# A change to a kernel

A Trainium2 kernel in Tile. Each change is traced through the code before it is run; then its result is given, and at the end why.

## The inputs

The reference program's inputs, by name, type and shape:

~~~text
x: float32 [2, 128, 256]
ctx_1024: float32 [2, 2048, 128]
mask_BxS2_bf1: bool [2, 2048]
L0_xattn_Wq: float32 [256, 2048]
L0_xattn_Wk: float32 [128, 1024]
L0_xattn_Wv: float32 [128, 1024]
L0_xattn_Wo: float32 [2048, 256]
L0_attn_W_in: float32 [256, 512]
L0_attn_conv_w: float32 [256, 256, 4]
L0_attn_conv_b: float32 [256]
L0_attn_W_x: float32 [256, 160]
L0_attn_W_dt: float32 [128, 256]
L0_attn_b_dt: float32 [256]
L0_attn_A_log: float32 [256, 16]
L0_attn_D: float32 [256]
L0_attn_W_out: float32 [256, 256]
L0_ffn_w1: float32 [1024, 256]
L0_ffn_w2: float32 [256, 1024]
L1_xattn_Wq: float32 [256, 256]
L1_xattn_bq: float32 [256]
L1_xattn_Wk: float32 [128, 256]
L1_xattn_bk: float32 [256]
L1_xattn_Wv: float32 [128, 256]
L1_xattn_bv: float32 [256]
L1_xattn_Wkv_dca: float32 [128, 512]
L1_xattn_bkv_dca: float32 [512]
L1_xattn_qn_w: float32 [16]
L1_xattn_qn_b: float32 [16]
L1_xattn_kn_w: float32 [16]
L1_xattn_kn_b: float32 [16]
L1_xattn_kn_dca_w: float32 [16]
L1_xattn_kn_dca_b: float32 [16]
L1_xattn_Wo: float32 [256, 256]
L1_xattn_bo: float32 [256]
L1_attn_qkv: float32 [256, 768]
L1_attn_o_proj: float32 [256, 256]
L1_attn_gamma: float32 [256]
L1_attn_beta: float32 [256]
L1_ffn_gate_W_packed: int32 [2048, 128]
L1_ffn_gate_scales: float32 [2048, 8]
L1_ffn_up_W_packed: int32 [2048, 128]
L1_ffn_up_scales: float32 [2048, 8]
L1_ffn_down_W_packed: int32 [256, 1024]
L1_ffn_down_scales: float32 [256, 64]
L2_xattn_Wq: float32 [256, 2048]
L2_xattn_Wk: float32 [128, 1024]
L2_xattn_Wv: float32 [128, 1024]
L2_xattn_Wo: float32 [2048, 256]
L2_attn_q_w: float32 [256, 256]
L2_attn_q_b: float32 [256]
L2_attn_k_w: float32 [256, 256]
L2_attn_k_b: float32 [256]
L2_attn_v_w: float32 [256, 256]
L2_attn_v_b: float32 [256]
L2_attn_o_w: float32 [256, 256]
L2_attn_o_b: float32 [256]
L2_attn_q_norm_gamma: float32 [16]
L2_attn_q_norm_beta: float32 [16]
L2_attn_k_norm_gamma: float32 [16]
L2_attn_k_norm_beta: float32 [16]
L2_ffn_norm_w: float32 [256]
L2_ffn_router_w: float32 [32, 256]
L2_ffn_w1: float32 [32, 256, 256]
L2_ffn_w2: float32 [32, 128, 256]
L2_ffn_sg: float32 [256, 256]
L2_ffn_su: float32 [256, 256]
L2_ffn_sd: float32 [256, 256]
L3_xattn_Wq: float32 [256, 2048]
L3_xattn_Wk: float32 [128, 1024]
L3_xattn_Wv: float32 [128, 1024]
L3_xattn_Wo: float32 [2048, 256]
L3_attn_in_proj_w: float32 [1288, 256]
L3_attn_out_proj_w: float32 [256, 512]
L3_attn_D: float32 [8]
L3_attn_dt_bias: float32 [8]
L3_attn_A_log: float32 [8]
L3_attn_bnorm_w: float32 [128]
L3_attn_cnorm_w: float32 [128]
L3_attn_ln_w: float32 [256]
L3_attn_ln_b: float32 [256]
L3_ffn_gate_w: float32 [8, 256]
L3_ffn_w13: float32 [8, 512, 256]
L3_ffn_w2: float32 [8, 256, 256]
L3_ffn_sw1: float32 [256, 256]
L3_ffn_sw2: float32 [256, 256]
L3_ffn_sw3: float32 [256, 256]
L3_ffn_expert_bias: float32 [8]
~~~

## The kernel

This version passes the check below. Parts that the changes do not touch are left out, as marked.

~~~python
import math
from contextlib import ExitStack
import numpy as np
import concourse.bass as bass
import concourse.tile as tile
from concourse import mybir
from concourse.masks import make_identity
F32 = mybir.dt.float32
F16 = mybir.dt.float16
BF16 = mybir.dt.bfloat16
I32 = mybir.dt.int32
U8 = mybir.dt.uint8
FP8 = mybir.dt.float8e4
AF = mybir.ActivationFunctionType
ALU = mybir.AluOpType
AX = mybir.AxisListType
P = 128
B = 2
T = 128
D = 256
S = 2048
NCH = 16
NEG = -1e30
RND = 1.5 * 2.0**23
SIZE = {F32: 4, I32: 4, mybir.dt.uint32: 4, F16: 2, BF16: 2, U8: 1}
XSLOTS = ((64, 8), (1024, 3))
SLOTS = ((64, 56), (512, 10), (1024, 11), (2048, 10), (4096, 13))
NE, NP, NT = 5, 2, 6
LAG, FREE = 4, 15
HI = (1, 1)
OS = 1
EXC = 0
HPX, HPB, HPS = 0, 0, 0
XS, XV, BG = 2, 2, 3
MXW = "xattn2"
PACE = {}
FPP, BTP = 1, 0
BGS = (("ctx1", "bit", "x1", "sa", "fp4", "mx"),)
MC = (1, 1, 1, 1)
def bc(ap, axis, n):
    ap = ap.unsqueeze(axis)
    shape = list(ap.shape)
    shape[axis] = n
    return ap.to_broadcast(shape)
class Net:
    def __init__(self, tc, ctx, I):
        self.tc, self.nc, self.I = tc, tc.nc, I
        nc = self.nc
        self.c = ctx.enter_context(tc.tile_pool(name="cst", bufs=1))
        self.s = ctx.enter_context(tc.tile_pool(name="wrk", bufs=1))
        self.pp = ctx.enter_context(tc.tile_pool(name="psm", bufs=1, space=bass.MemoryType.PSUM))
        self.dr = ctx.enter_context(tc.tile_pool(name="drm", bufs=1, space=bass.MemoryType.DRAM))
        self.n = 0
        self.cx, self.kv, self.streams, self.done, self.busy = {}, {}, {}, set(), False
        self.idf = self.const("idf", [P, P], F32)
        make_identity(nc, self.idf)
        self.idb = self.const("idb", [P, P], BF16)
        nc.vector.tensor_copy(self.idb, self.idf)
        self.idh = self.const("idh", [P, P], F16)
        nc.vector.tensor_copy(self.idh, self.idf)
        self.ident = {F32: self.idf, BF16: self.idb, F16: self.idh}
        self.ones = self.const("ones", [P, P], F32)
        nc.gpsimd.memset(self.ones, 1.0)
        self.b14 = self.const("b14", [P, 1], F32)
        nc.gpsimd.memset(self.b14, 10.0 * math.log(2.0))
        self.oneb = self.const("oneb", [P, P], BF16)
        nc.gpsimd.memset(self.oneb, 1.0)
        self.iota = self.const("iota", [P, 32], F32)
        nc.gpsimd.iota(self.iota, [[1, 32]], base=0, channel_multiplier=0, allow_small_or_imprecise_dtypes=True)
        self.bmask = self.const("bmask", [P, 8], F32)
        nc.gpsimd.memset(self.bmask, 1.0)
        nc.gpsimd.affine_select(out=self.bmask, in_=self.bmask, compare_op=ALU.is_ge, fill=0.0, base=0,
                                pattern=[[-16, 8]], channel_multiplier=1)
        nc.gpsimd.affine_select(out=self.bmask, in_=self.bmask, compare_op=ALU.is_ge, fill=0.0, base=15,
                                pattern=[[16, 8]], channel_multiplier=-1)
        self.up = self.const("up", [P, P], F32)
        self.low = self.const("low", [P, P], F32)
        self.cmask = self.const("cmask", [P, P], F32)
        for m, base, step, cm, on, off in ((self.up, 0, 1, -1, 1.0, 0.0), (self.low, -1, -1, 1, 1.0, 0.0),
                                           (self.cmask, 0, -1, 1, 0.0, NEG)):
            nc.gpsimd.memset(m, on)
            nc.gpsimd.affine_select(out=m, in_=m, compare_op=ALU.is_ge, fill=off, base=base, pattern=[[step, P]],
                                    channel_multiplier=cm)
        self.fold = self.const("fold", [P, 64], F32)
        nc.vector.tensor_tensor(self.fold, self.idf[:, :64], self.idf[:, 64:], ALU.add)
    def name(self, s):
        self.n += 1
        return f"{s}_{self.n}"
    def const(self, tag, shape, dt):
        return self.c.tile(shape, dt, tag=tag, name=tag)
    def t(self, tag, shape, dt=F32, bufs=1):
        n = SIZE[dt]
        for k in shape[1:]:
            n *= k
        if self.th[3]:
            size, num = next((s, k) for s, k in XSLOTS if n <= s)
            return self.s.tile([P] + list(shape[1:]), dt, tag=f"x{size}", name=self.name(tag), bufs=num)[: shape[0]]
        size, num = next((s, k) for s, k in SLOTS if n <= s)
        return self.s.tile([P] + list(shape[1:]), dt, tag=f"s{size}", name=self.name(tag), bufs=num)[: shape[0]]
    def x_tile(self, b):
        return self.c.tile([P, D], F32, tag=f"x{b}", name=self.name("x"), bufs=2)
    def ps(self, shape=(P, 512), dt=F32):
        tag, k = (("xs", XS), ("bg", BG))[self.th[2]]
        return self.pp.tile(list(shape), dt, tag=tag, name=self.name(tag), bufs=k)
    def acc(self, shape):
        tag, k = (("xv", XV), ("bav", 1))[self.th[2]]
        return self.pp.tile(list(shape), F32, tag=tag, name=self.name(tag), bufs=k)
    def mm(self, out, lhsT, rhs, start, stop):
        self.nc.tensor.matmul(out, lhsT, rhs, start=start, stop=stop)
    def mm3(self, out, lh, ll, rh, rl, start, stop):
        self.mm(out, lh, rh, start, False)
        self.mm(out, lh, rl, False, False)
        self.mm(out, ll, rh, False, stop)
    def tr(self, out, in_):
        n = in_.shape[0]
        self.nc.tensor.transpose(out, in_, self.ident[in_.dtype][:n, :n])
    def split(self, src, hi, lo, scale=None, hi_eng="act", lo_eng="dve"):
        nc = self.nc
        if hi_eng == "act":
            if scale is None:
                nc.scalar.copy(hi, src)
            else:
                nc.scalar.mul(hi, src, scale)
        elif scale is None:
            nc.vector.tensor_copy(hi, src)
        else:
            nc.vector.tensor_scalar(hi, src, scale, None, ALU.mult)
        if scale is not None:
            nc.vector.scalar_tensor_tensor(lo, src, scale, hi, ALU.mult, ALU.subtract)
        elif lo_eng == "pool":
            nc.gpsimd.tensor_tensor(lo, src, hi, ALU.subtract)
        else:
            nc.vector.tensor_tensor(lo, src, hi, ALU.subtract)
    def load(self, tag, name, shape, dt=F32, bufs=1, src=None):
        t = self.t(tag, shape, dt, bufs)
        self.nc.sync.dma_start(t, self.I[name] if src is None else src)
        return t
    def rstd(self, out, var, eps, scale=1.0, tag="rs"):
        nc = self.nc
        n, p = var.shape[-1], var.shape[0]
        h = self.t(f"{tag}h{n}", [P, n], bufs=2)[:p]
        t = self.t(f"{tag}t{n}", [P, n], bufs=2)[:p]
        r = self.t(f"{tag}r{n}", [P, n], bufs=2)[:p]
        nc.vector.tensor_scalar(h, var, 0.5 * scale, 0.5 * eps, ALU.mult, ALU.add)
        ti, ri = t.bitcast(I32), r.bitcast(I32)
        nc.vector.tensor_scalar(ti, h.bitcast(I32), 1, None, ALU.arith_shift_right)
        nc.vector.tensor_scalar(ri, ti, -1.0, float(0x5F3759DF - (1 << 22) - (1 << 31)), ALU.mult, ALU.add)
        for k in range(3):
            if n == 1:
                nc.vector.scalar_tensor_tensor(t, r, h, r, ALU.mult, ALU.mult)
            else:
                nc.vector.tensor_tensor(t, r, r, ALU.mult)
                nc.vector.tensor_tensor(t, t, h, ALU.mult)
            nc.vector.scalar_tensor_tensor(out if k == 2 else r, t, 1.5, r, ALU.subtract, ALU.mult)
    def ln(self, out, x, b, eps=1e-5):
        nc = self.nc
        st = self.t("lnst", [P, 6])
        mv = self.t("lnmv", [P, 2])
        r = self.t("lnr", [P, 1])
        nc.vector.bn_stats(st, x)
        nc.vector.bn_aggr(mv, st)
        self.rstd(r, mv[:, 1:2], eps)
        nc.vector.tensor_scalar(out, x, mv[:, 0:1], r, ALU.subtract, ALU.mult)
    def xnorm(self, x, b):
        xn = self.t("xn", [P, D], bufs=2)
        self.ln(xn, x, b)
        return xn
    def transT(self, src, b, n=2):
        ps = self.ps([P, n, T])
        for k in range(n):
            self.tr(ps[:, k], src[:, k * P : (k + 1) * P])
        return ps
    def xT32(self, xn, b):
        ps = self.transT(xn, b)
        o = self.t("xT", [P, 2, T], bufs=2)
        self.nc.scalar.copy(o, ps)
        return o
    def xT16(self, xn, b):
        ps = self.transT(xn, b)
        h = self.t("xTh", [P, 2, T], F16, bufs=2)
        l = self.t("xTl", [P, 2, T], F16, bufs=2)
        self.split(ps, h, l)
        return h, l
    def prep_ctx(self, b):
        nc = self.nc
        idx = self.t("idx", [P, NCH])
        nc.gpsimd.iota(idx, [[1, NCH]], base=0, channel_multiplier=NCH, allow_small_or_imprecise_dtypes=True)
        I = self.I
        m8 = self.load("m8", "", [P, NCH], U8, src=I["maskN"][b])
        cn = [self.load("cn", "", [P, 8, P], src=I["ctxN"][b][:, 8 * k : 8 * k + 8]) for k in range(2)]
        hs = [slice(1024 * k, 1024 * k + 1024) for k in range(2)]
        mr = [self.load("mr", "", [P, 1024], U8, src=I["maskR"][b : b + 1, h].to_broadcast([P, 1024])) for h in hs]
        cT = [self.load("cT", "", [P, 1024], src=I["ctxT"][b][:, h]) for h in hs]
        mf = self.t("mf", [P, NCH])
        nc.vector.tensor_copy(mf, m8)
        key = self.t("key", [P, NCH])
        nc.vector.memset(key, 1e6)
        nc.vector.copy_predicated(key, m8, idx)
        mn = self.t("mn", [P, 1])
        nc.vector.tensor_reduce(mn, key, AX.X, ALU.min)
        ps = self.ps()
        self.tr(ps[:1, :P], mn)
        m1 = self.t("m1", [1, 1])
        nc.vector.tensor_reduce(m1, ps[:1, :P], AX.X, ALU.min)
        self.mm(ps[:, 256:257], self.ones[:1, :], m1, True, True)
        oh = self.t("oh", [P, NCH])
        nc.vector.tensor_scalar(oh, idx, ps[:, 256:257], None, ALU.is_equal)
        pr = self.ps()
        for j in range(NCH):
            self.mm(pr[:, 0:1], cn[j // 8][:, j % 8], oh[:, j : j + 1], j == 0, j == NCH - 1)
        row = self.t("row", [P, 1])
        nc.vector.tensor_copy(row, pr[:, 0:1])
        h = self.const(f"cTh{b}", [P, S], F16)
        l = self.const(f"cTl{b}", [P, S], F16)
        ah = self.const(f"cah{b}", [P, NCH, P + 1], F16)
        al = self.const(f"cal{b}", [P, NCH, P], F16)
        for k in range(2):
            cs = self.t("cs", [P, 1024])
            nc.vector.tensor_copy(cs, row.to_broadcast([P, 1024]))
            nc.vector.copy_predicated(cs, mr[k], cT[k])
            self.split(cs, h[:, hs[k]], l[:, hs[k]], lo_eng="pool")
        yield 8
        for k in range(2):
            js = slice(8 * k, 8 * k + 8)
            nc.vector.tensor_tensor(cn[k], cn[k], bc(mf[:, js], 2, P), ALU.mult)
            self.split(cn[k], ah[:, js, :P], al[:, js], lo_eng="pool")
        nc.vector.tensor_copy(ah[:, :, P], mf)
        self.cx[b] = h, l, ah, al
        self.done.add(f"ctx{b}")
        yield 4
    def wait(self, key):
        while key not in self.done:
            yield 1
    def xattn(self, b, x, L):
        nc = self.nc
        cTh, cTl, cah, cal = self.cx[b]
        I = self.I
        xT = self.xT32(self.xnorm(x, b), b)
        sc = 1.0 / math.sqrt(128.0)
        st = [dict() for _ in range(8)]
        hd = [dict() for _ in range(16)]
        xt = lambda tag, sh, dt=F32, k=1: self.s.tile(sh, dt, tag=tag, name=self.name(tag), bufs=k)
        ya = xt("xya", [P, D], F32, 2)
        def wload(g):
            s = st[g]
            s["wq"] = xt("xwq", [P, 2, D], F32, 2)
            nc.sync.dma_start(s["wq"], I[f"{L}_Wq"][:, :, g * D : (g + 1) * D])
            s["wk"] = xt("xwk", [P, P], F32, 2)
            nc.sync.dma_start(s["wk"], I[f"{L}_WkT"][:, g])
        def wload2(g):
            s = st[g]
            s["wv"] = xt("xwv", [P, P], F32, 2)
            nc.sync.dma_start(s["wv"], I[f"{L}_Wv"][:, g])
            s["wo"] = xt("xwo", [P, 2, D], F32, 2)
            nc.sync.dma_start(s["wo"], I[f"{L}_Wo"][:, 2 * g : 2 * g + 2])
        def qproj(g):
            s = st[g]
            wq = s.pop("wq")
            xg = self.pp.tile([P, 2 * T], F32, tag="xv", name=self.name("xv"), bufs=XV)
            for i in range(2):
                for c in range(2):
                    self.mm(xg[:, i * T : (i + 1) * T], wq[:, c, i * P : (i + 1) * P], xT[:, c], c == 0, c == 1)
            s["q32"] = xt("xq", [P, 2 * T], F32, 2)
            nc.scalar.copy(s["q32"], xg)
        def qk(g):
            s = st[g]
            xg = self.pp.tile([P, 2 * T], F32, tag="xv", name=self.name("xv"), bufs=XV)
            self.mm(xg, s.pop("wk"), s.pop("q32"), True, True)
            qh = xt("xqh", [P, 2 * T], F16, 2)
            ql = xt("xql", [P, 2 * T], F16, 2)
            self.split(xg, qh, ql)
            s["q"] = qh, ql
        def scores(h, k):
            qh, ql = (z[:, (h % 2) * T : (h % 2 + 1) * T] for z in st[h // 2]["q"])
            if k == 0:
                hd[h]["mx"] = xt("xmx", [P, 4], F32, 3)
            S_ = hd[h]["S", k] = xt("xE", [P, 1024], F32, NE)
            for a in range(2):
                pt = self.ps()
                r = slice(1024 * k + 512 * a, 1024 * k + 512 * a + 512)
                self.mm3(pt, qh, ql, cTh[:, r], cTl[:, r], True, True)
                nc.vector.tensor_scalar(S_[:, 512 * a : 512 * a + 512], pt, 1.0, -3e38, ALU.mult, ALU.max,
                                        accum_out=hd[h]["mx"][:, 2 * k + a : 2 * k + a + 1])
        def expo(h, k):
            if k == 0:
                m = xt("xm", [P, 2], F32, 3)
                nc.vector.tensor_reduce(m[:, :1], hd[h]["mx"], AX.X, ALU.max)
                nc.vector.tensor_scalar(m[:, 1:], m[:, :1], -sc, 10.0 * math.log(2.0), ALU.mult, ALU.add)
                hd[h]["m"] = m
            ex = hd[h].pop(("S", k))
            nc.scalar.activation(ex, ex, AF.Exp, bias=hd[h]["m"][:, 1:], scale=sc)
            hl = xt("xP", [P, 2, 1024], F16, NP)
            self.split(ex, hl[:, 0], hl[:, 1], hi_eng="act" if HI[k] else "dve", lo_eng="pool")
            pT = hd[h][k] = xt("xPT", [P, 16, T], F16, NT)
            nc.sync.dma_start(pT, hl.rearrange("p a s -> p (a s)"), transpose=True)
        def av(h, k):
            pT = hd[h].pop(k)
            if k == 0:
                hd[h]["pa"] = self.pp.tile([P, P + 1], F32, tag="xv", name=self.name("xv"), bufs=XV)
            pa = hd[h]["pa"]
            for j in range(8):
                c = 8 * k + j
                self.mm(pa, pT[:, j], cah[:, c], c == 0, False)
                self.mm(pa[:, :P], pT[:, j], cal[:, c], False, False)
                self.mm(pa, pT[:, 8 + j], cah[:, c], False, c == NCH - 1)
            if k == 0:
                return
            rs = xt("xrs", [P, 1], F32, 2)
            nc.vector.tensor_scalar(rs, pa[:, P:], 1e-30, None, ALU.max)
            nc.vector.reciprocal(rs, rs)
            if h % 2 == 0:
                st[h // 2]["o"] = xt("xo", [P, 2, P], F32, 2)
            nc.scalar.mul(st[h // 2]["o"][:, h % 2], pa[:, :P], rs)
        def otr(g):
            o = st[g].pop("o")
            xg = self.pp.tile([P, 2 * T], F32, tag="xv", name=self.name("xv"), bufs=XV)
            for i in range(2):
                self.tr(xg[:, i * T : (i + 1) * T], o[:, i])
            st[g]["oc"] = xt("xoc", [P, 2 * T], F32, 1)
            nc.scalar.copy(st[g]["oc"], xg)
        def vproj(g):
            xg = self.pp.tile([P, 2 * T], F32, tag="xv", name=self.name("xv"), bufs=XV)
            self.mm(xg, st[g].pop("wv"), st[g].pop("oc"), True, True)
            st[g]["OT"] = xt("xOT", [P, 2 * T], F32, 1)
            nc.scalar.copy(st[g]["OT"], xg)
        def oproj(g):
            OT, wo = st[g].pop("OT"), st[g].pop("wo")
            xg = self.pp.tile([P, D], F32, tag="xv", name=self.name("xv"), bufs=XV)
            for i in range(2):
                self.mm(xg, OT[:, i * T : (i + 1) * T], wo[:, i], i == 0, i == 1)
            out = self.x_tile(b) if g == 7 else ya
            nc.vector.tensor_tensor(out, xg, ya if g else x, ALU.add)
            return out
        ok = lambda h: 0 <= h < 16
        for g in range(2):
            wload(g)
        qproj(0)
        qk(0)
        yield 5
        for h in range(16 + LAG + 4):
            e = h - LAG
            if h % 2 == 0 and ok(h):
                if ok(h + 4):
                    wload(h // 2 + 2)
# ... lines 345 to 347 left out
            if ok(h - 1):
                expo(h - 1, 0)
            if ok(h) and ok(h + 2 - h % 2):
                (qk if h % 2 else qproj)(h // 2 + 1)
            if ok(e):
                av(e, 0)
            yield 3.3
            if e % 2 == 0 and ok(e - 2):
                otr(e // 2 - 1)
            if e % 2 and ok(e - 3):
                vproj((e - 3) // 2)
            if e % 2 == 0 and ok(e - 4):
                xo = oproj(e // 2 - 2)
            if ok(h):
# ... lines 362 to 366 left out
            if h == FREE:
                self.busy = False
                self.done.add("first")
            yield 3.3
        yield 2
        return xo
    def softplus(self, out, z, tag):
        nc = self.nc
        sh = list(z.shape)
        e, s, s2, p = (self.t(f"{tag}{k}", sh) for k in range(4))
        nc.vector.scalar_tensor_tensor(e, z, -1.0, z, ALU.mult, ALU.max)
        nc.scalar.activation(e, e, AF.Exp, scale=-1.0)
# ... lines 379 to 388 left out
    def mamba(self, b, x):
        nc = self.nc
        t = lambda tag, sh, dt=F32: self.t(f"ma_{tag}", sh, dt)
        I = self.I
        vec = self.load("ma_vec", "L0a_vec", [P, 2, 19])
# ... lines 394 to 399 left out
        A = t("A", [P, 2, 16])
# ... lines 401 to 418 left out
        sr = t("sr", [P, 2, T])
        th = t("th", [P, 2, T])
        nc.scalar.activation(th, ps[:, 2:4], AF.Tanh, scale=0.5)
        nc.vector.scalar_tensor_tensor(sr, th, 1.0, ps[:, 2:4], ALU.add, ALU.mult)
        yield 4
        pc = self.ps([P, 2, T])
        for o in range(2):
            for c in range(2):
                for k in range(4):
                    self.mm(pc[:, o], conv[c][:, k, o * P : (o + 1) * P], xcp[:, c, k : k + T],
                            c == 0 and k == 0, c == 1 and k == 3)
        xs = t("xs", [P, 2, T])
        nc.vector.tensor_tensor(xs, pc, bc(cb, 2, T), ALU.add)
# ... lines 432 to 459 left out
        def bcast(tag, n0):
            o = t(tag, [P, 8, T])
            for a in (0, 4):
                pb = self.ps([P, 4, T])
                for k in range(4):
                    n = n0 + a + k
                    self.mm(pb[:, k], sel[:, n : n + 1].to_broadcast([64, P]), bch, True, True)
                nc.scalar.copy(o[:, a : a + 4], pb)
            return o
        f = lambda a: a.rearrange("p n t -> p (n t)")
        py = self.acc([P, 2, T])
        self.mm(py, self.idf, Du, True, False)
        for half in range(2):
            n0 = 8 * half
            Bn = bcast("Bn", n0)
            Cn = bcast("Cn", 16 + n0)
            for o in range(2):
# ... lines 477 to 484 left out
                nc.vector.tensor_tensor_scan(f(hB), f(dA), f(hB), 0.0, ALU.mult, ALU.add)
                (nc.gpsimd if MC[2 * half + o] else nc.vector).tensor_tensor(hB, hB, Cn, ALU.mult)
                for n in range(8):
                    self.mm(py[:, o], self.idf, hB[:, n], False, half + o == 2 and n == 7)
                yield 5
        y = t("y", [P, 2, T])
        nc.vector.scalar_tensor_tensor(y, py, 0.5, sr, ALU.mult, ALU.mult)
        po = self.ps([P, D])
        for c in range(2):
            self.mm(po, y[:, c], Wout[:, c], c == 0, False)
        for c in range(2):
            self.mm(po[:, c * P : (c + 1) * P], xs[:, c], self.idf, False, c == 1)
        xo = self.x_tile(b)
        nc.vector.tensor_tensor(xo, po, x, ALU.add)
        yield 3
        return xo
    def prep_bit(self):
        nc = self.nc
        w = {}
        for i, (k, q, n) in enumerate((("w1", 2, 1024), ("w2", 8, D))):
# ... lines 505 to 518 left out
            for z in range(2):
                if BTP:
                    nc.gpsimd.tensor_scalar(hf[z], hf[z], sc, RND, ALU.mult, ALU.add)
                    nc.gpsimd.tensor_scalar(hf[z], hf[z], -RND, 1.0, ALU.add, ALU.mult)
                    nc.gpsimd.tensor_scalar(qf[:, 1024 * z : 1024 * z + 1024], hf[z], 1.0, -1.0, ALU.min, ALU.max)
                else:
                    nc.vector.tensor_scalar(hf[z], hf[z], sc, RND, ALU.mult, ALU.add)
                    nc.vector.tensor_scalar(hf[z], hf[z], RND - 1.0, RND + 1.0, ALU.max, ALU.min)
# ... lines 527 to 576 left out
        py = self.ps([P, D])
# ... lines 578 to 584 left out
    def gelu2(self, out, h, h2):
        nc = self.nc
        nc.vector.tensor_scalar(h2, h2, 0.044715, 1.0, ALU.mult, ALU.add)
        nc.vector.tensor_tensor(h2, h2, h, ALU.mult)
        nc.scalar.activation(h2, h2, AF.Tanh, scale=0.7978845608028654)
        nc.vector.scalar_tensor_tensor(out, h2, 1.0, h, ALU.add, ALU.mult)
    def center(self, w, n):
        nc = self.nc
        p = w.shape[0]
        g = w.rearrange("p (h d) -> p h d", d=16)
        m = self.t("ctr", [P, n], bufs=2)[:p]
        nc.vector.tensor_reduce(m, g, AX.X, ALU.add)
        nc.vector.tensor_scalar(m, m, 1.0 / 16, None, ALU.mult)
        nc.vector.tensor_tensor(g, g, bc(m, 2, 16), ALU.subtract)
    def ln16(self, k, g, bt, tag):
        nc = self.nc
        p = k.shape[0]
        k3 = k.rearrange("p (h d) -> p h d", d=16)
        sq = self.t(f"{tag}sq", [P, D])[:p]
        nc.scalar.activation(sq, k, AF.Square)
        v = self.t(f"{tag}v", [P, 16])[:p]
        nc.vector.tensor_reduce(v, sq.rearrange("p (h d) -> p h d", d=16), AX.X, ALU.add)
        self.rstd(v, v, 1e-6, 1.0 / 16)
        nc.vector.tensor_tensor(k3, k3, bc(v, 2, 16), ALU.mult)
        nc.vector.tensor_tensor(k3, k3, bc(g[:p], 1, 16), ALU.mult)
        nc.vector.tensor_tensor(k3, k3, bc(bt[:p], 1, 16), ALU.add)
    def prep_x1(self):
        nc = self.nc
        I = self.I
# ... lines 614 to 621 left out
        self.xw = self.dr.tile([P, 3, D], F32, tag="x1w", name="x1w")
        for b in range(B):
            KS = self.dr.tile([8, P, S], F16, tag=f"x1k{b}", name=f"x1k{b}")
            VS = self.dr.tile([8, P, NCH, 34], F32, tag=f"x1v{b}", name=f"x1v{b}")
            DS = self.dr.tile([P, 2, 2, 8, 16], F32, tag=f"x1d{b}", name=f"x1d{b}")
            KR = KS.rearrange("r (i k e) s -> k (r i) e s", i=2, k=4)
            nc.sync.dma_start(KR[3], I["ones16"].to_broadcast([16, 16, S]))
            V = [self.t("x1_V", [P, 4, 4, 34]) for _ in range(2)]
            for v in V:
                nc.vector.memset(v.rearrange("p r j (i e) -> p (r j i) e", e=17)[:, :, 16:17], 1.0)
            for a in range(4):
# ... lines 633 to 636 left out
                K = self.t("x1_K", [P, 4, D])
# ... lines 638 to 690 left out
            KD = self.t("x1_KD", [P, 2, 2, 8, 16])
# ... lines 692 to 702 left out
    def prep_sa(self):
        nc = self.nc
        self.sw = self.dr.tile([2, P, 3, D], F32, tag="saw", name="saw")
        for i, k in enumerate("qk"):
            w = self.t("sa_w", [P, 3, D])
            nc.sync.dma_start(w[:, :2], self.I[f"L2a_{k}"])
            nc.sync.dma_start(w[:, 2], self.I["L2a_vec"][:, D * i : D * i + D].to_broadcast([P, D]))
            self.center(w.rearrange("p c d -> p (c d)"), 48)
            nc.sync.dma_start(self.sw[i], w)
            yield 4
        self.done.add("sa")
    def x1(self, b, x):
        nc = self.nc
        I = self.I
        M = P - 1
        t = lambda tag, sh, dt=F32: self.t(f"x1_{tag}", sh, dt)
        Wo = self.load("x1_Wo", "L1x_Wo", [P, 2, D])
        vec = t("vec", [P, 608])
# ... lines 721 to 730 left out
        KD = self.load("x1_KD", "", [P, 2, 2, 8, 16], src=DSd)
        KD, VD = KD[:, 0], KD[:, 1]
# ... lines 733 to 741 left out
        nc.vector.tensor_tensor(qa, q3, bc(w["kb"], 1, 16), ALU.mult)
        nc.vector.tensor_reduce(qb, qa, AX.X, ALU.add)
        nc.vector.tensor_tensor(qa, q3, bc(w["kw"], 1, 16), ALU.mult)
        QS = t("QS", [P, 16, 64], F16)
# ... lines 746 to 751 left out
        QB = t("QB", [P, 8, 2, T], F16)
# ... lines 753 to 755 left out
        def stackq(r0, n):
            pt = self.ps([P, n, T], F16)
            for r in range(n):
                self.tr(pt[:, r], QS[:, 2 * (r0 + r) : 2 * (r0 + r) + 2].rearrange("p a e -> p (a e)"))
            nc.vector.tensor_copy(QB[0:64, r0 : r0 + n, 0], pt[0:64])
            nc.scalar.copy(QB[64:128, r0 : r0 + n, 1], pt[64:128])
# ... lines 762 to 788 left out
        V = {}
        def maxima(r, a):
            if a == 0:
                ks[r] = t("KS", [P, NCH, P], F16)
                nc.sync.dma_start(ks[r].rearrange("p j s -> p (j s)"), KSd[r])
            i, a = divmod(a, 4)
            pt = self.ps([P, 4, P])
            self.mm(pt[:, :, :M], QB[:, r, i], ks[r][:, 4 * a : 4 * a + 4, :M], True, True)
            nc.vector.tensor_reduce(mx[:, 2 * r + i, a : a + 1], pt[:, :, :M], AX.XY, ALU.max)
        def setmax(r):
            h = slice(2 * r, 2 * r + 2)
            nc.vector.tensor_reduce(m[:, h], mx[:, h], AX.X, ALU.max, negate=True)
            nc.vector.tensor_copy(QS[:, h, 50], m[:, h])
            nc.vector.tensor_tensor(QS[:, h, 51], m[:, h], QS[:, h, 50], ALU.subtract)
            stackq(r, 1)
        OT = []
        def weigh(r, a):
# ... lines 806 to 817 left out
            for k in range(2):
                for i in range(2):
                    g = 32 * (2 * k + i)
                    o = 34 * (2 * a + k) + 17 * i
                    nc.tensor.matmul(pa[g : g + 32, r % 4], V[r][:M, o : o + 32], e[:M, k, i],
                                     start=(a == 0), stop=(a == 7), tile_position=(0, g))
            if r % 4 == 3 and a == 7:
                o = t("OT", [P, 4, T])
                nc.scalar.copy(o, pa)
# ... lines 827 to 848 left out
        py = self.ps([P, D])
# ... lines 850 to 856 left out
    def causal(self, b, x):
        nc = self.nc
        t = lambda tag, sh, dt=F32: self.t(f"ca_{tag}", sh, dt)
        qkv = [self.load("ca_qkv", "", [P, 768], src=self.I["L1a_qkv"][:, c]) for c in range(2)]
        wo = self.load("ca_o", "L1a_o", [P, 2, D])
# ... lines 862 to 903 left out
        py = self.ps([P, D])
# ... lines 905 to 910 left out
    def dequant(self, W, c, a, sc, q):
# ... lines 912 to 920 left out
        for z in range(q):
            if FPP:
                nc.scalar.mul(w[:, z], f[:, z, :2], 4096.0)
                nc.gpsimd.tensor_tensor(w[:, z], w[:, z], s3[:, z], ALU.mult)
            else:
                nc.vector.scalar_tensor_tensor(w[:, z], f[:, z, :2], 4096.0, s3[:, z], ALU.mult, ALU.mult)
        w = w.rearrange("p q e n -> p (q e n)")
# ... lines 928 to 930 left out
    def prep_fp4(self):
        nc = self.nc
        I = self.I
        self.fw = {k: self.dr.tile([4, P, 2, 2, 512], F16, tag=f"fw_{k}", name=f"fw_{k}") for k in "gud"}
        for blk in range(4):
            for k in "gud":
# ... lines 937 to 939 left out
                for g in range(8):
                    if k == "d":
                        src = I["L1f_ds"].rearrange("(q g) n -> g q n", g=8)[g : g + 1, 2 * blk : 2 * blk + 2]
                        nc.sync.dma_start(sc.rearrange("p (q n) -> p q n", q=2)[16 * g : 16 * g + 16],
                                          src.to_broadcast([16, 2, D]))
                    else:
                        nc.sync.dma_start(sc[16 * g : 16 * g + 16], I[f"L1f_{k}s"][g : g + 1, r].to_broadcast([16, 512]))
                a = self.t("fp_a", [P, 512], I32)
                W = self.t("fp_W", [P, 2, 2, 512], F16)
                self.dequant(W, c, a, sc, 2 if k == "d" else 1)
                nc.sync.dma_start(self.fw[k][blk], W)
                yield 6
        self.done.add("fp4")
    def fp4ffn(self, b, x):
# ... lines 954 to 963 left out
        py = self.acc([P, D])
        for n in range(0, 16, 4):
            W = {k: self.load("fp_W", "", [P, 2, 2, 512], F16, src=self.fw[k][n // 4]) for k in "gud"}
# ... lines 967 to 993 left out
    def selfattn(self, b, x):
        nc = self.nc
        t = lambda tag, sh, dt=F32: self.t(f"sa_{tag}", sh, dt)
        w = {k: self.load(f"sa_{k}", f"L2a_{k}", [P, 2, D]) for k in "vo"}
        vec = t("vec", [P, 576])
# ... lines 999 to 1024 left out
        KB = [t("KB", [P, 8, T]) for _ in range(2)]
        for hf in range(2):
            nc.vector.tensor_tensor(KB[hf], bc(pk[:, hf], 1, 8), bc(self.bmask, 2, T), ALU.mult)
        E = []
# ... lines 1029 to 1058 left out
        py = self.ps([P, D])
# ... lines 1060 to 1066 left out
    def swiglu(self, ps, n, wts, b, tag):
        nc = self.nc
        th = self.t(f"{tag}th", [P, n, P], bufs=2)
        a = self.t(f"{tag}a", [P, n, P], bufs=2)
        nc.scalar.activation(th, ps[:, :, :P], AF.Tanh, scale=0.5)
        nc.vector.scalar_tensor_tensor(a, th, 1.0, ps[:, :, :P], ALU.add, ALU.mult)
        if wts is None:
            nc.vector.scalar_tensor_tensor(a, a, 0.5, ps[:, :, P:], ALU.mult, ALU.mult)
        else:
            for i in range(n):
                nc.vector.scalar_tensor_tensor(a[:, i], a[:, i], wts[:, i : i + 1], ps[:, i, P:], ALU.mult, ALU.mult)
# ... lines 1078 to 1081 left out
    def moe(self, b, x):
        nc = self.nc
        t = lambda tag, sh, dt=F32: self.t(f"mo_{tag}", sh, dt)
        wr = self.load("mo_r", "L2f_router", [P, 2, 32])
        wgu = self.load("mo_gu", "L2f_gu", [P, 2, 512])
# ... lines 1087 to 1119 left out
        py = self.acc([P, D])
# ... lines 1121 to 1124 left out
        for c in range(2):
            self.mm(py, aT[:, c], wsd[:, c], c == 0, False)
        yield 3
        for e in range(0, 32, 4):
            w1 = [self.load("mo_w1", "", [P, 4 * D], src=self.I["L2f_w1"][:, c, e * D : (e + 4) * D]) for c in range(2)]
            w2 = self.load("mo_w2", "", [P, 4, D], src=self.I["L2f_w2"][:, e : e + 4])
            for a in (0, 2):
# ... lines 1132 to 1135 left out
                for i in range(2):
                    self.mm(py, aT[:, i], w2[:, a + i], False, e + a + i == 31)
                yield 3.5
        nc.vector.tensor_tensor(xn, xn, x, ALU.add)
# ... lines 1140 to 1143 left out
    def topidx(self, val, b):
        nc = self.nc
        m8 = self.t("m8", [P, 8])
        i8 = self.t("i8", [P, 8], mybir.dt.uint32)
        ix = self.t("ix", [P, 8])
        nc.vector.max(m8, val)
        nc.vector.max_index(i8, m8, val)
        nc.vector.tensor_copy(ix, i8)
        return ix
    def ssd(self, b, x):
        nc = self.nc
        t = lambda tag, sh, dt=F32: self.t(f"sd_{tag}", sh, dt)
        cols = ((1024, 264), (512, 512), (0, 512))
        win = [self.load("sd_in", "", [P, 2, n], src=self.I["L3a_in"][:, :, o : o + n]) for o, n in cols]
# ... lines 1158 to 1174 left out
        def proj(i):
            p = self.ps([P, cols[i][1]])
            for c in range(2):
                self.mm(p, uT[:, c], win[i][:, c], c == 0, c == 1)
            return p
        pbc = proj(0)
        dt = t("dt", [P, 8])
        nc.vector.tensor_tensor(dt, pbc[:, 256:], w["dtb"], ALU.add)
        sq = t("sq", [P, P])
        v = t("v", [P, 2])
# ... lines 1185 to 1190 left out
        dts = t("dts", [P, 8])
        self.softplus(dts, dt, "sd_sp")
        nc.vector.tensor_tensor(dts, dts, w["A"], ALU.mult)
        R = t("R", [P, 8, T])
# ... lines 1195 to 1206 left out
        G = t("G", [P, T])
        nc.vector.tensor_tensor(G, pg, self.up, ALU.mult)
        yield 6
        E = t("E", [P, 8, T])
# ... lines 1211 to 1216 left out
        py = self.ps()
# ... lines 1218 to 1236 left out
    def qdq(self, out, v, n, eng2):
# ... lines 1238 to 1240 left out
        A = self.t("qd_A", [P, n * 32])
# ... lines 1242 to 1254 left out
    def prep_mx(self):
        nc = self.nc
        self.mw = {}
        for k, n in (("w13", 8), ("w2", 4)):
            W = self.mw[k] = self.dr.tile([n, P, 2, 512], BF16, tag=f"mw_{k}", name=f"mw_{k}")
# ... lines 1260 to 1273 left out
    def mx(self, b, x):
        nc = self.nc
        t = lambda tag, sh, dt=F32: self.t(f"mx_{tag}", sh, dt)
        gate = self.load("mx_gate", "L3f_gate", [P, 2, 8])
        s13 = self.load("mx_s13", "L3f_s13", [P, 2, 512])
# ... lines 1279 to 1288 left out
        nc.scalar.activation(sc, pl, AF.Tanh, scale=0.5)
        nc.vector.tensor_scalar(sc, sc, 0.5, 0.5, ALU.mult, ALU.add)
        nc.vector.tensor_tensor(ch, sc, eb, ALU.add)
        ix = self.topidx(ch, b)
        wk, s = t("wk", [P, 2]), t("s", [P, 1])
        oh = t("oh", [P, 2, 8])
        DG = t("DG", [P, 2, 8, T], BF16)
        for k in range(2):
            nc.vector.tensor_scalar(oh[:, k], self.iota[:, :8], ix[:, k : k + 1], None, ALU.is_equal)
            nc.vector.scalar_tensor_tensor(tmp, oh[:, k], 1.0, sc, ALU.mult, ALU.mult, accum_out=wk[:, k : k + 1])
            for e in range(8):
                nc.vector.tensor_scalar(DG[:, k, e], self.idb, oh[:, k, e : e + 1], None, ALU.mult)
        nc.vector.tensor_scalar(s, wk[:, 0:1], wk[:, 1:2], 1e-20, ALU.add, ALU.add)
        nc.vector.reciprocal(s, s)
        r = t("r", [P, 2, D])
        for k in range(2):
            nc.vector.tensor_scalar(wk[:, k : k + 1], wk[:, k : k + 1], s, None, ALU.mult)
            nc.vector.tensor_scalar(r[:, k], xn, wk[:, k : k + 1], None, ALU.mult)
        yield 8
        yield from self.wait("mx")
        def route(r):
            q = t("q", [P, 2, D], BF16)
            self.qdq(q.rearrange("p k d -> p (k d)"), r.rearrange("p k d -> p (k d)"), 16, nc.vector)
            M = []
            for k in range(2):
                m = t("M", [P, 2, 8, T], BF16)
                for c in range(2):
                    for a in range(2):
                        pt = self.ps([P, 4, T])
                        self.mm(pt, q[:, k, c * P : (c + 1) * P], DG[:, k, 4 * a : 4 * a + 4], True, True)
                        nc.scalar.copy(m[:, c, 4 * a : 4 * a + 4], pt)
                M.append(m)
            return M
        M = route(r)
        yield 8
        w = [self.load("mx_w13", "", [P, 2, 512], BF16, src=self.mw["w13"][e]) for e in range(8)]
        h = t("hh", [P, 2, D])
        for k in range(2):
            ph = self.ps()
            for e in range(8):
                for c in range(2):
                    self.mm(ph, M[k][:, c, e], w[e][:, c], e + c == 0, e + c == 8)
            th = t("th", [P, D])
            nc.scalar.activation(th, ph[:, :D], AF.Tanh, scale=0.5)
            nc.vector.scalar_tensor_tensor(th, th, 1.0, ph[:, :D], ALU.add, ALU.mult)
            nc.vector.scalar_tensor_tensor(h[:, k], th, 0.5, ph[:, D:], ALU.mult, ALU.mult)
            yield 5
        M = route(h)
        yield 8
        py = self.acc([P, D])
        ps = self.ps([P, 2, 2, P])
        for c in range(2):
            self.mm(ps.rearrange("p a g n -> p (a g n)"), xT[:, c], s13[:, c], c == 0, c == 1)
        aT = self.swiglu(ps.rearrange("p a g n -> p a (g n)"), 2, None, b, "mx_s")
        for c in range(2):
            self.mm(py, aT[:, c], s2[:, c], c == 0, False)
        yield 4
        for a in range(4):
            w = self.load("mx_w2", "", [P, 2, 2, D], BF16, src=self.mw["w2"][a].rearrange("p c (e n) -> p c e n", e=2))
            for k in range(2):
                for e in range(2):
                    for c in range(2):
                        self.mm(py, M[k][:, c, 2 * a + e], w[:, c, e], False, a == 3 and k + e + c == 3)
        xo = self.x_tile(b)
        nc.vector.tensor_tensor(xo, py, x, ALU.add)
        yield 6
        return xo
    def chain(self, b):
        me = self.th
        self.streams[b] = me
        me[4] = b
        me[2] = None
        x = self.x_tile(b)
        self.nc.sync.dma_start(x, self.I["x"][b])
        if b:
            yield from self.wait("first")
        yield from self.wait(f"ctx{b}")
        for f in (self.xattn0, self.mamba, self.bitffn, self.x1, self.causal, self.fp4ffn, self.xattn2, self.selfattn,
                  self.moe, self.xattn3, self.ssd, self.mx):
            if f in (self.xattn0, self.xattn2, self.xattn3):
                me[2] = None
                while self.busy or EXC and self.other()[2] == 0 and not self.other()[3]:
                    yield 1
                self.busy = True
                me[2], me[3] = 0, True
            else:
                self.swap()
            me[6] = PACE.get((f.__name__, b), 1.0)
            self.done.add(f.__name__)
            x = yield from f(b, x)
            me[2], me[3] = None, False
        self.nc.sync.dma_start(self.O[b], x)
    def other(self):
        return self.streams.get(1 - self.th[4], [0, 0, None, False])
    def swap(self):
        if self.th[4] is not None:
            self.th[2] = 1 if self.other()[2] != 1 else 0
    def drive(self, gens):
        th = [[0.0, g, 1, False, None, k, 1.0] for k, g in enumerate(gens)]
        res = {}
        while th:
            self.th = a = min(th, key=lambda z: z[0])
            hp = HPX if a[3] else HPB if a[4] is None else HPS
            try:
                if hp:
                    with self.tc.high_priority(hp):
                        a[0] += next(a[1]) * a[6]
                else:
                    a[0] += next(a[1]) * a[6]
            except StopIteration as e:
                res[a[5]] = e.value
                th.remove(a)
        return res
    def xattn0(self, b, x):
        return self.xattn(b, x, "L0")
    def xattn2(self, b, x):
        return self.xattn(b, x, "L2")
    def xattn3(self, b, x):
        return self.xattn(b, x, "L3")
    def back(self, names):
        for n in names:
            self.th[6] = PACE.get((n, 2), 1.0)
            if n == "mx" and MXW:
                yield from self.wait(MXW)
            yield from self.prep_ctx(1) if n == "ctx1" else getattr(self, "prep_" + n)()
    def run(self, out):
        self.O = out
        self.drive([self.prep_ctx(0)])
        self.drive([self.chain(0), self.chain(1)] + [self.back(n) for n in BGS])
def layout(inputs):
    A = {k: np.asarray(v) for k, v in inputs.items()}
    o = {}
    ct = A["ctx_1024"]
    c4 = ct.reshape(B, P, NCH, 128)
    o["ctxT"] = c4.transpose(0, 3, 2, 1).reshape(B, P, S)
    o["ctxN"] = c4
    o["ctxD"] = c4[:, P - 1].transpose(0, 2, 1)
    mk = A["mask_BxS2_bf1"].reshape(B, P, NCH)
    mk = mk.view(np.uint8) if mk.dtype == np.bool_ else mk
    o["maskN"] = mk
    o["maskR"] = mk.transpose(0, 2, 1).reshape(B, S)
    for L in ("L0", "L2", "L3"):
        o[f"{L}_Wq"] = A[f"{L}_xattn_Wq"].reshape(2, P, 2048).transpose(1, 0, 2)
        o[f"{L}_WkT"] = A[f"{L}_xattn_Wk"].reshape(P, 8, P).transpose(2, 1, 0)
        o[f"{L}_Wv"] = A[f"{L}_xattn_Wv"].reshape(P, 8, P)
        o[f"{L}_Wo"] = A[f"{L}_xattn_Wo"].reshape(16, P, D).transpose(1, 0, 2)
    o["x"] = A["x"]
    def rows(w, q):
        return w.reshape(q, P, -1).transpose(1, 0, 2)
    a = {k[8:]: v for k, v in A.items() if k.startswith("L0_attn_")}
    o["L0a_Win"] = rows(a["W_in"], 2)
    o["L0a_conv"] = a["conv_w"].transpose(1, 2, 0).reshape(2, P, 4, D).transpose(1, 0, 2, 3)
    o["L0a_Wx"] = rows(np.concatenate([a["W_x"], a["W_x"][:, P:]], 1), 2)
    o["L0a_Wdt"] = a["W_dt"]
    o["L0a_Wout"] = rows(a["W_out"], 2)
    o["L0a_vec"] = rows(np.concatenate([a["conv_b"][:, None], a["b_dt"][:, None], a["D"][:, None], a["A_log"]], 1), 2)
    o["L0f_w1"] = rows(A["L0_ffn_w1"].T, 2)
    o["L0f_w2"] = rows(A["L0_ffn_w2"].T, 8)
    a = {k[9:]: v for k, v in A.items() if k.startswith("L1_xattn_")}
    o["L1x_Wq"], o["L1x_Wo"] = rows(a["Wq"], 2), rows(a["Wo"], 2)
    o["L1x_kv"] = np.concatenate([a["Wk"], a["Wv"]], 1).reshape(P, 16, 2, 16).transpose(0, 2, 1, 3).reshape(P, 512)
    o["ones16"] = np.ones((1, 1, S), np.float16)
    o["L1x_kvd"] = a["Wkv_dca"]
    bkv = np.concatenate([a["bk"], a["bv"]]).reshape(16, 2, 16)
    o["L1x_bk"] = bkv[:, 0].reshape(1, D)
    o["L1x_vec"] = np.concatenate([a["bq"], a["bkv_dca"], bkv[:, 1].reshape(-1)])[None]
    o["L1x_vec2"] = np.concatenate([a[k] for k in ("bo", "qn_w", "qn_b", "kn_w", "kn_b", "kn_dca_w", "kn_dca_b")])[None]
    a = {k[8:]: v for k, v in A.items() if k.startswith("L1_attn_")}
    o["L1a_qkv"], o["L1a_o"] = rows(a["qkv"], 2), rows(a["o_proj"], 2)
    o["L1a_vec"] = np.stack([a["gamma"], a["beta"]])[None]
    a = {k[7:]: v for k, v in A.items() if k.startswith("L1_ffn_")}
    perm = np.arange(2048).reshape(8, P, 2).transpose(0, 2, 1).reshape(-1)
    for k, n in (("g", "gate"), ("u", "up")):
        o[f"L1f_{k}"] = a[f"{n}_W_packed"].T[:, perm]
        o[f"L1f_{k}s"] = a[f"{n}_scales"].T[:, perm]
    o["L1f_d"] = rows(a["down_W_packed"].T, 8).reshape(P, 2048)
    o["L1f_ds"] = a["down_scales"].T
    a = {k[8:]: v for k, v in A.items() if k.startswith("L2_attn_")}
    for k in "qkvo":
        o[f"L2a_{k}"] = rows(a[k + "_w"], 2)
    o["L2a_vec"] = np.concatenate([a[k] for k in ("q_b", "k_b", "v_b", "o_b")])[None]
    o["L2a_vec2"] = np.concatenate([a[k] for k in ("q_norm_gamma", "q_norm_beta", "k_norm_gamma", "k_norm_beta")])[None]
    def pairs(g, u):
        return rows(np.stack([g.reshape(D, 2, P), u.reshape(D, 2, P)], 2).reshape(D, 512), 2)
    a = {k[7:]: v for k, v in A.items() if k.startswith("L2_ffn_")}
    o["L2f_router"] = rows(a["router_w"].T, 2)
    o["L2f_nw"] = a["norm_w"][None]
    o["L2f_gu"], o["L2f_sd"] = pairs(a["sg"], a["su"]), rows(a["sd"], 2)
    o["L2f_w1"] = rows(a["w1"].transpose(1, 0, 2).reshape(D, 32 * D), 2)
    o["L2f_w2"] = a["w2"].transpose(1, 0, 2)
    a = {k[8:]: v for k, v in A.items() if k.startswith("L3_attn_")}
    o["L3a_in"], o["L3a_out"] = rows(a["in_proj_w"].T, 2), rows(a["out_proj_w"].T, 4)
    o["L3a_vec"] = np.concatenate([a[k] for k in ("ln_w", "ln_b", "bnorm_w", "cnorm_w", "D", "dt_bias", "A_log")])[None]
    a = {k[7:]: v for k, v in A.items() if k.startswith("L3_ffn_")}
    o["L3f_gate"] = rows(a["gate_w"].T, 2)
# ... lines 1484 to 1486 left out
    o["L3f_w2"] = a["w2"].reshape(16, P, D).transpose(1, 0, 2)
    return {k: np.ascontiguousarray(v) for k, v in o.items()}
def kernel(**inputs):
    import concourse.bacc as bacc
    from concourse.bass_utils import run_bass_kernel_spmd
    arrays = layout(inputs)
    nc = bacc.Bacc("TRN2", target_bir_lowering=False, num_devices=1)
    I = {k: nc.dram_tensor(f"in_{k}", v.shape, mybir.dt.from_np(v.dtype), kind="ExternalInput").ap() for k, v in arrays.items()}
    out = nc.dram_tensor("out", (B, T, D), F32, kind="ExternalOutput").ap()
    with tile.TileContext(nc, schedule_with_timeline_sim=True) as tc:
        with ExitStack() as ctx:
            Net(tc, ctx, I).run(out)
    r = run_bass_kernel_spmd(nc, [{f"in_{k}": v for k, v in arrays.items()}], core_ids=[0])
    return r.results[0]["out"]
~~~

## The check

Each version is built for the chip and then run in the instruction-level simulator with its race detector on. The run must end, and the outputs must be finite and agree with the reference within bounds. A version can fail by a data race, a semaphore race, a deadlock, NaN or inf, wrong values, a read of memory that it has not written, or a refusal by the build. The simulator fills memory that was never written with NaN and refuses most reads of bytes that still belong to an earlier tile. Tile gives a tile its slot at its first write; tiles of one tag take their slots in the order in which the code first writes them, while other ready work may be reordered; a deadlock over slots is found when the kernel is built.

## Change 1, to the kernel above

~~~diff
--- before.py
+++ after.py
@@ -23,7 +23,9 @@
 NEG = -1e30
 RND = 1.5 * 2.0**23
 SIZE = {F32: 4, I32: 4, mybir.dt.uint32: 4, F16: 2, BF16: 2, U8: 1}
-XSLOTS = ((64, 8), (1024, 3))
+XSLOTS = ((64, 56), (512, 10), (1024, 14), (2048, 4), (4096, 13))
+GSLOTS = ()
+PX = (0, 0, 1)
 SLOTS = ((64, 56), (512, 10), (1024, 11), (2048, 10), (4096, 13))
 NE, NP, NT = 5, 2, 6
 LAG, FREE = 4, 15
@@ -34,6 +36,7 @@
 XS, XV, BG = 2, 2, 3
 MXW = "xattn2"
 PACE = {}
+SW = 1
 FPP, BTP = 1, 0
 BGS = (("ctx1", "bit", "x1", "sa", "fp4", "mx"),)
 MC = (1, 1, 1, 1)
@@ -50,7 +53,7 @@
         self.s = ctx.enter_context(tc.tile_pool(name="wrk", bufs=1))
         self.pp = ctx.enter_context(tc.tile_pool(name="psm", bufs=1, space=bass.MemoryType.PSUM))
         self.dr = ctx.enter_context(tc.tile_pool(name="drm", bufs=1, space=bass.MemoryType.DRAM))
-        self.n = 0
+        self.n = self.np = 0
         self.cx, self.kv, self.streams, self.done, self.busy = {}, {}, {}, set(), False
         self.idf = self.const("idf", [P, P], F32)
         make_identity(nc, self.idf)
@@ -92,15 +95,17 @@
         n = SIZE[dt]
         for k in shape[1:]:
             n *= k
-        if self.th[3]:
-            size, num = next((s, k) for s, k in XSLOTS if n <= s)
-            return self.s.tile([P] + list(shape[1:]), dt, tag=f"x{size}", name=self.name(tag), bufs=num)[: shape[0]]
-        size, num = next((s, k) for s, k in SLOTS if n <= s)
-        return self.s.tile([P] + list(shape[1:]), dt, tag=f"s{size}", name=self.name(tag), bufs=num)[: shape[0]]
+        c, slots = ("g", GSLOTS) if self.th[4] is None and GSLOTS else (("x", XSLOTS), ("s", SLOTS))[self.th[2]]
+        size, num = next((s, k) for s, k in slots if n <= s)
+        return self.s.tile([P] + list(shape[1:]), dt, tag=f"{c}{size}", name=self.name(tag), bufs=num)[: shape[0]]
     def x_tile(self, b):
         return self.c.tile([P, D], F32, tag=f"x{b}", name=self.name("x"), bufs=2)
     def ps(self, shape=(P, 512), dt=F32):
         tag, k = (("xs", XS), ("bg", BG))[self.th[2]]
+        if self.th[2] == 0 and not self.th[3]:
+            self.np += 1
+            if PX[self.np % len(PX)]:
+                tag, k = "xv", XV
         return self.pp.tile(list(shape), dt, tag=tag, name=self.name(tag), bufs=k)
     def acc(self, shape):
         tag, k = (("xv", XV), ("bav", 1))[self.th[2]]
@@ -239,7 +244,7 @@
         sc = 1.0 / math.sqrt(128.0)
         st = [dict() for _ in range(8)]
         hd = [dict() for _ in range(16)]
-        xt = lambda tag, sh, dt=F32, k=1: self.s.tile(sh, dt, tag=tag, name=self.name(tag), bufs=k)
+        xt = self.t
         ya = xt("xya", [P, D], F32, 2)
         def wload(g):
             s = st[g]
@@ -1381,8 +1386,13 @@
     def other(self):
         return self.streams.get(1 - self.th[4], [0, 0, None, False])
     def swap(self):
-        if self.th[4] is not None:
-            self.th[2] = 1 if self.other()[2] != 1 else 0
+        o = self.other()
+        if o[2] is None:
+            o = [0, 0, None, False]
+        if SW and not o[3]:
+            self.th[2] = self.th[4] if o[2] != self.th[4] else 1 - self.th[4]
+        else:
+            self.th[2] = 1 if o[2] != 1 else 0
     def drive(self, gens):
         th = [[0.0, g, 1, False, None, k, 1.0] for k, g in enumerate(gens)]
         res = {}
~~~

### Trace

1. Hunks in order, without judgement.
 - `XSLOTS` grows from two classes to five: tags x64×56, x512×10, x1024×14, x2048×4, x4096×13. `GSLOTS = ()` and `PX = (0, 0, 1)` are added.
 - `SW = 1` is added, and `self.np` is a new counter.
 - `t()` selects tags x or s by `self.th[2]`, no longer by `self.th[3]`.
 - `ps()` sends every third tile of a non-xattn thread with `th[2] == 0` to PSUM tag xv.
 - `xt = self.t` moves every private xattn tag into the shared x classes.
 - `swap()` gives each chain index 0 or 1 by its batch number and by what the other chain holds.

2. Index legality. Can `(("x", XSLOTS), ("s", SLOTS))[self.th[2]]` meet None? `drive` starts each thread with index 1, so prep work uses s. `chain` sets None, then `x_tile` takes the const pool without `t()`. Before each block, either `me[2], me[3] = 0, True` or `swap()` assigns an integer. `GSLOTS` is empty, so the conditional falls through. With `o[2]` None, `swap()` substitutes the default list. The index is always defined; closed.

3. Signatures. `xt("xwq", [P, 2, D], F32, 2)` matches `t(tag, shape, dt, bufs)`. The result is sliced `[: shape[0]]`, which is 128 rows in every xattn call. `hl.rearrange("p a s -> p (a s)")` still sees [P, 2, 1024], contiguous. Class lookup: xmx 16 B to x64, xwk 512 B to x512, xq 1024 B to x1024, xwq 2048 B to x2048, xE, xP and xPT 4096 B to x4096. All find a class.

4. PSUM. Tags xs 2, xv 2, bg 3, bav 1 make eight banks. Redirected `ps()` tiles are at most 512 fp32, one bank, in a tag that exists already. The bank count stays 8, which is what the Trainium skill's PSUM page gives per partition.

5. Does one xattn fit in the merged classes? Its peak in x4096 in code order is about 4 xE, 1 xP and 7 xPT, 12 of 13. An xPT that must wait is released by `av`, which takes no x4096 slot. In x2048, two wq and up to five wo compete for four slots, but `qproj` frees a wq without needing x2048. Lines 345 to 347 and 362 to 366 are left out, so this count is approximate. No cycle shows from one xattn alone.

6. Can a non-xattn block hold x slots? Chain 0 leaves xattn0 while chain 1 is inside its own, so `o[3]` is true and chain 0 gets 1. Chain 1 then leaves with `o[2] == 1 == th[4]` and gets 0. So chain 1's mamba, and the blocks that it begins after that until chain 0 enters xattn2, use x, with four 2048-byte slots where s has ten.

7. mx with index 0: `w = [... for e in range(8)]` makes eight tiles of 2·512·2 = 2048 B, and the loop `for k in range(2)` reads all eight twice. Does w[4] wait for ever? The k = 1 matmuls with w[0] to w[3] write another `ph` and depend on nothing from w[4], so they may be issued early and free those slots. It is tight, but no cycle is proved.

8. x1 with index 0: `x1_Wo` 2048 B, `KD` 2·2·8·16·4 = 2048 B, `QS` 16·64·2 = 2048 B, and `OT` 4·128·4 = 2048 B made twice. Wo evidently serves the final `py`, and OT is kept in a list. If VD also lasts to the end, Wo, KD, QS and the first OT fill all four slots by r = 4, and a further 2048-byte tile could starve. The size of `e` and the last use of VD are in left-out lines, so this stays a possible deadlock.

9. Both chains can have index 0 together: chain 0 enters xattn2 while chain 1 is still inside a block begun with 0, since `EXC = 0` checks nothing. Live counts in x2048 and xv then add up. This adds pressure; a definite cycle would need hidden lines.

10. Space, since five classes now stand beside a full s set. SBUF per partition, before the change:
 - Constants. idf 512, idb 256, idh 256, ones 512, b14 32, oneb 256, iota 128, bmask 32, up, low and cmask 1536, fold 256: 3776. cTh and cTl over two b: 4·4096 = 16384. cah 2·16·129·2 = 8256, cal 8192. x tiles 2·2·1024 = 4096. Sum 40704.
 - s: 56·64 + 10·512 + 11·1024 + 10·2048 + 13·4096 = 3584 + 5120 + 11264 + 20480 + 53248 = 93696.
 - Private xattn tags: xya 2048, xwq 4096, xwk 1024, xwv 1024, xwo 4096, xq 2048, xqh 1024, xql 1024, xE, xP and xPT 13·4096 = 53248, xo 2048, xoc 1024, xOT 1024, small tiles padded to 32 B 256. Sum 73984.
 - Old x classes: 8 slots padded to 32 B (largest is lnst, 24 B) 256, plus 3·1024 = 3072. Sum 3328.
 - Total 211712 bytes, or 206.75 KiB.

11. After the change, the private tags and old x classes, 77312 bytes, are replaced by x: 3584 + 5120 + 14336 + 8192 + 53248 = 84480. Total 40704 + 93696 + 84480 = 218880 bytes, or 213.75 KiB. The Trainium skill's SBUF page gives 224 KiB active less 16 KiB of DMA-descriptor scratch, about 208 KiB or 212992 bytes. The old version fits with 1280 bytes to spare; the new one is over by 5888.

12. Could slots be smaller than their class names, since a slot is the size of the largest tile of its tag? x4096 holds xE at 4096, x2048 holds xwq at 2048, x1024 holds xya at 1024, x512 holds xwk at 512. Only x64 might shrink: at 32 B it saves 1792, leaving 217088, still 4096 bytes over. In s, `cn` is 4096, prep_x1's `KD` is 2048, `cs` is 4096 and prep_sa's centring keeps small tiles. s64 at 32 B would save another 1792, still over. Both pools are open for the whole kernel through one ExitStack, so nothing overlaps in time. Hidden constants could only add. The overflow stands.

13. Weighing. The space overflow is independent of the schedule and is met when pools get addresses, so it outranks the possible slot deadlocks of steps 8 and 9. The remaining doubt is the exact limit, given only as about 208 KiB; with more room, a deadlock in x2048 or xv would be next. The forecast is that the build refuses the kernel for lack of SBUF space.

Verdict before the run: the build refuses it (chance of passing: 12 in 100).

### Result

The version was refused by the build.

~~~text
ValueError: Not enough space for pool "wrk" with 174 kb per partition, max_allocated=0 in MemoryType.SB. There was 168.03125 kb per partition left
  Pool allocated at kernel.py:53
  line 1507, in kernel: with ExitStack() as ctx:
~~~

## Trying a fix

Steps 10 to 12 found it: the `x` and `s` classes of pool "wrk" add up to 84480 + 93696 = 178176 bytes, the message's 174 kb, against 168.03125 kb left. The enlarged `XSLOTS` caused it; a repair within this pool must shed at least 6112 bytes.

~~~diff
--- before.py
+++ after.py
@@ -24,5 +24,5 @@
 RND = 1.5 * 2.0**23
 SIZE = {F32: 4, I32: 4, mybir.dt.uint32: 4, F16: 2, BF16: 2, U8: 1}
-XSLOTS = ((64, 56), (512, 10), (1024, 14), (2048, 4), (4096, 13))
+XSLOTS = ((64, 56), (512, 10), (1024, 11), (2048, 6), (4096, 11))
 GSLOTS = ()
 PX = (0, 0, 1)
~~~

The `x` classes fall to 77312 bytes and the pool to 171008, or 167 kb, so it fits. A lone xattn can wait for an `xPT` slot, since `av` frees one without taking any x4096 slot. Six slots in x2048 ease step 8, where `x1` may hold Wo, KD, QS and OT. A block and an xattn sharing index 0 can still deadlock over slots or over PSUM tag `xv`. Chance of passing: 52 in 100.

The patched version passed the check.

The pass confirms that the build now places pool "wrk" and that this schedule has no slot deadlock. The patch cures the fault for the check; the patched version was not run on a chip. It keeps the shared classes and gives up three x1024 and two x4096 slots, adding two x2048 slots. That the two added slots were needed is untested: the forecast's use of step 8 rests on left-out lines. Trimming `SLOTS` was another place.

## Why change 1 failed

The rule is in the message: a pool must fit in what is left per partition. Tile adds up, for every tag of the pool, its `bufs` times a slot as large as the tag's largest tile. Before the change the private xattn tags and the small x classes took 77312 bytes beside the s set. The pool then needed 171008 bytes, or 167 KiB, and fitted by 1056.

On a chip. The build refuses this version, so no program exists and nothing reaches a chip.

The trace in hindsight. The forecast of a refusal was right, and steps 10 and 11 decided it. Step 11's "over by 5888" is 6112 by the message, and its "1280 bytes to spare" is 1056. The 224 bytes lie in "cst" or in the limit, which the printed lines do not separate. Step 12's "s64 at 32 B" cannot occur: `idx` is [P, NCH] in F32, 64 bytes. The full 174 KiB also rules out a smaller x64.

Steps 5, 8 and 9 rested partly on left-out lines. Whether four x2048 slots would have deadlocked stays open, since the refusal came first and the patched version has six. Its pass shows that this schedule, with whatever sharing of index 0 occurs in it, has no deadlock with the patched counts.

To carry over. When a change alters a pool's tags, `bufs` or largest tiles, add up slots times padded slot size for every tag of the pool and compare with the space left. Here 7 KiB of growth met about 1 KiB of room.
